# A change to a kernel

A Trainium2 kernel in raw Bass. Each change is traced through the code before it is run; then its result is given, and at the end why.

## The inputs

From the reference program:

~~~python
kernel_name = 'mk_adaln_ffn_d2_seqx_r8_81d26d'
~~~

The reference program's inputs, by name, type and shape:

~~~text
x: float32 [8, 128, 512]
itok_B_0_23: int32 [8]
itok_B_0_15: int32 [8]
L0_cond_W: float32 [512, 512]
L0_cond_b: float32 [512]
L0_cond_lora_As: float32 [32, 512, 16]
L0_cond_lora_Bs: float32 [32, 16, 512]
L0_ffn_A: float32 [4, 16, 512]
L0_ffn_B: float32 [4, 512, 16]
L0_ffn_Wr: float32 [4, 512]
L1_cond_weight: float32 [16, 512, 512]
L1_ffn_W_base: float32 [512, 512]
L1_ffn_b_base: float32 [512]
L1_ffn_W_gate: float32 [8, 512]
L1_ffn_A: float32 [8, 16, 512]
L1_ffn_B: float32 [8, 512, 16]
~~~

## The kernel

This version passes the check below. Parts that the changes do not touch are left out, as marked.

~~~python
import concourse.bass as bass
from concourse import mybir
from contextlib import ExitStack
def adaln_ffn_kernel(nc, xT_dram, xn_dram, head_dram, lora_dram, up0_dram, cond1_dram,
                     mix1_dram, up1_dram, bias1_dram, sidx_dram, slots_dram, out_dram):
    fp32 = mybir.dt.float32
    fp32r = mybir.dt.float32r
    i32 = mybir.dt.int32
    ALU = mybir.AluOpType
    ACT = mybir.ActivationFunctionType
    AX = mybir.AxisListType
    P = 128
    NB, T, D = out_dram.shape
    K = D // P
    E0 = 4
    E1 = 8
    R = 16
    U0 = E0 * R
    Q0 = E0 + U0
    Q1 = E1 + E1 * R
    M1 = Q1 + D
    OA = D // 2
    CA = Q1 + OA
    CB = D - OA
    NP = NB // 2
    NR = NB - 2
    WARM = 2
    LORA_SCALE = 2.0
    FFN0_SCALE = 4.0
    ctx = ExitStack()
    with ctx:
        def sb(name, shape, dt=fp32):
            return ctx.enter_context(nc.sbuf_tensor(name, shape, dt))
        def sem(name):
            return ctx.enter_context(nc.semaphore(name))
        xT = sb("xT", [P, NB, K, T])
        xn = sb("xn", [T, NB, D])
        C_BIAS = K * Q0
        C_ID = C_BIAS + K
        C_LOW0 = C_ID + P
        C_LOW1 = C_LOW0 + E0 * E0
        C_MINE = C_LOW1 + E1 * E1
        C_BASE = C_MINE + NB
# ... lines 44 to 46 left out
        ident = head[:, C_ID:C_LOW0]
# ... lines 48 to 51 left out
        sidx = sb("sidx", [P, 2], i32)
# ... lines 53 to 58 left out
        BROW = (2 * R, 0)
# ... lines 60 to 70 left out
        up0b = sb("up0b", [2 * U0, D], fp32r)
        biasf = sb("biasf", [2 * U0, D])
        mix1f = sb("mix1f", [P, K * M1])
        mix1h = sb("mix1h", [P, K * M1], fp32r)
        mix1l = sb("mix1l", [P, K * M1], fp32r)
        up1f = sb("up1f", [E1 * R, D])
        up1h = sb("up1h", [E1 * R, D], fp32r)
        up1l = sb("up1l", [E1 * R, D], fp32r)
        cond1f = [sb(f"cond1f{s}", [P, K, D]) for s in range(3)]
# ... lines 80 to 86 left out
        hw1 = [sb(f"hw1{s}", [T, E1 * R]) for s in range(2)]
        hw1Th = [sb(f"hw1Th{s}", [E1 * R, T], fp32r) for s in range(2)]
        hw1Tl = [sb(f"hw1Tl{s}", [E1 * R, T], fp32r) for s in range(2)]
        out_sb = [sb(f"out_sb{s}", [T, D]) for s in range(2)]
        def route_tiles(tag, nb, e):
            return {n: sb(f"{n}{tag}", [T, nb] + s) for n, s in dict(
                lg=[e], top=[1], low=[e], ex=[e], gt=[e, e], eq=[e, e], eqm=[e, e], ahead=[e, e],
                rank=[e], w=[e], total=[1], inv=[1], gate=[e]).items()}
        UNIT = [(0, 2), (2, NB)]
        r0 = [route_tiles(f"_0{u}", b1 - b0, E0) for u, (b0, b1) in enumerate(UNIT)]
        r1 = route_tiles("_1", 1, E1)
        def mix_part(t, part):
            at = t[:, 0:K * CA] if part == 0 else t[:, K * CA:K * M1]
            return at.rearrange("p (k n) -> p k n", k=K)
        bank = [ctx.enter_context(nc.psum_tensor(f"bank{i}", [P, 512], fp32)) for i in range(8)]
# ... lines 102 to 109 left out
        h0T_ps = bank[1][:, 0:T]
        hw0T_ps = [bank[3], bank[4], bank[7]]
        HWU = [(0, 2), (2, 6), (6, NB)]
        delta0_ps = [[bank[2], bank[3]], [bank[3], bank[7]], [bank[3], bank[7]], [bank[3], bank[3]]]
        y_ps = [bank[2] if b == 1 else bank[0] for b in range(NB)]
        yT_ps = bank[1]
        hw1T_ps = bank[2]
        outA_ps = [bank[5][:, 0:CA], bank[6][:, 0:CA]]
        outB_ps = [bank[4][:, 0:CB], bank[7][:, 0:CB]]
        sidx_in = sem("sidx_in")
        slots_in = sem("slots_in")
        idx_ready = sem("idx_ready")
        lora_in = sem("lora_in")
        HEAD = [(0, C_BASE + D), (C_BASE + D, C_BASE + 3 * D), (C_BASE + 3 * D, C_BASE + 4 * D)]
# ... lines 124 to 127 left out
        mix1_in = [sem(f"mix1_in{c}") for c in range(2)]
        up1_in = sem("up1_in")
        bias1_in = sem("bias1_in")
        cond1_in = [sem(f"cond1_in{s}") for s in range(3)]
        warm_zero = sem("warm_zero")
        pads_set = sem("pads_set")
# ... lines 134 to 157 left out
        hw0Tb_ready = sem("hw0Tb_ready")
# ... lines 159 to 161 left out
        bias1_hi = sem("bias1_hi")
        bias1_lo = sem("bias1_lo")
        delta0_done = sem("delta0_done")
        x1T_ready = sem("x1T_ready")
        mix1_hi = sem("mix1_hi")
        mix1_lo = [sem(f"mix1_lo{c}") for c in range(2)]
        up1_hi = sem("up1_hi")
        up1_lo = sem("up1_lo")
        cond1_hi = sem("cond1_hi")
        cond1_lo = sem("cond1_lo")
        x1_hi = sem("x1_hi")
        x1_lo = sem("x1_lo")
        yTf_ready = sem("yTf_ready")
        y_done = sem("y_done")
        y_ready = sem("y_ready")
# ... lines 177 to 184 left out
        hw1T_done = sem("hw1T_done")
        hw1T_hi = sem("hw1T_hi")
        hw1T_lo = sem("hw1T_lo")
        out_done = sem("out_done")
        out_ready = sem("out_ready")
        stored_last = [sem(f"stored_last{c}") for c in range(2)]
        stored = [sem(f"stored{s}") for s in range(2)]
        block = ctx.enter_context(nc.Block())
        @block.sync
        def _(sp):
            for c, (c0, c1) in enumerate(HEAD):
                sp.dma_start(head[:, c0:c1], head_dram[:, c0:c1]).then_inc(head_in[c], 16)
            def load_x(j):
                sp.dma_start(xT[:, 2 * j:2 * j + 2], xT_dram[:, 2 * j:2 * j + 2]).then_inc(x_in[j], 16)
            def load_xn(j):
                sp.dma_start(xn[:, 2 * j:2 * j + 2], xn_dram[:, 2 * j:2 * j + 2]).then_inc(xn_in[j], 16)
            def load_cond(b):
                s = sp.value_load(slots[0:1, b:b + 1], min_val=0, max_val=cond1_dram.shape[0] - 1)
                if b in (3, 4, 5):
                    sp.wait_ge(y_done, b - 2)
                elif b >= 6:
                    sp.wait_ge(cond1_lo, 2 * (b - 5))
                sp.dma_start(cond1f[b % 3][:], cond1_dram[bass.ds(s, 1)].rearrange("s p k n -> p (s k) n")
                             ).then_inc(cond1_in[b % 3], 16)
            def load_mix(c):
                cols = slice(0, K * CA) if c == 0 else slice(K * CA, K * M1)
                sp.dma_start(mix1f[:, cols], mix1_dram[:, cols]).then_inc(mix1_in[c], 16)
            load_x(0)
            sp.wait_ge(slots_in, 16)
            sp.wait_ge(idx_ready, 1)
            load_x(1)
            load_x(2)
            load_x(3)
            sp.dma_start(up0f[:], up0_dram).then_inc(up0_in, 16)
            load_cond(0)
            load_cond(1)
            load_mix(0)
            load_mix(1)
            load_cond(2)
            sp.dma_start(up1f[:], up1_dram).then_inc(up1_in, 16)
            sp.wait_ge(pads_set, 7)
            for row in (U0, U0 + 32):
                sp.dma_start(biasf[row:row + 1], bias1_dram).then_inc(bias1_in, 16)
            load_xn(0)
            load_cond(3)
            load_xn(1)
            load_cond(4)
            load_xn(2)
            load_cond(5)
            load_xn(3)
            load_cond(6)
            load_cond(7)
            sp.wait_ge(out_ready, 2 * NB - 1)
            sp.dma_start(out_dram[NB - 1, :, 0:OA], out_sb[1][:, 0:OA]).then_inc(stored_last[0], 16)
        @block.gpsimd
        def _(pool):
            TT = nc.gpsimd.tensor_tensor
            pool.wait_ge(idx_ready, 1)
            nc.gpsimd.indirect_dma_start(lora[:], None, lora_dram, bass.IndirectOffsetOnAxis(ap=idx[:, 0:1], axis=0)
                                         ).then_inc(lora_in, 16)
            for u in range(2):
                nc.gpsimd.memset(h0[u][:], 0.0).then_inc(pads_set, 1)
            pool.wait_ge(pads_set, 2)
            for u in range(2):
                nc.gpsimd.memset(h0[u][:, BROW[u] // R, 0:1], 1.0).then_inc(pads_set, 1)
            pool.wait_ge(pads_set, 4)
            nc.gpsimd.memset(biasf[U0:2 * U0], 0.0).then_inc(pads_set, 1)
            nc.gpsimd.memset(up0l[U0:2 * U0].bitcast(fp32), 0.0).then_inc(pads_set, 1)
            nc.gpsimd.memset(hw0Tb[U0:2 * U0].bitcast(fp32), 1.0).then_inc(pads_set, 1)
            pool.wait_ge(pads_set, 7)
            pool.wait_ge(up0_hi, 1)
            TT(up0l[0:U0], up0f[0:U0], up0h[0:U0].bitcast(fp32), ALU.subtract).then_inc(up0_lo, 1)
            TT(up0b[0:U0], up0f[0:U0], up0h[0:U0].bitcast(fp32), ALU.subtract).then_inc(up0b_lo, 1)
            pool.wait_ge(up0_lo, 1)
            pool.wait_ge(up0b_lo, 1)
            pool.wait_ge(hw0_ready, 6)
            for c in range(2):
                pool.wait_ge(mix1_hi, c + 1)
                half = slice(c * K // 2 * CA, (c + 1) * K // 2 * CA)
                TT(mix1l[:, half], mix1f[:, half], mix1h[:, half].bitcast(fp32), ALU.subtract).then_inc(mix1_lo[0], 1)
            pool.wait_ge(mix1_lo[0], 2)
            pool.wait_ge(hw0T_hi, 3)
            nc.gpsimd.tensor_copy(hw0Tb[0:U0], hw0T[0:U0]).then_inc(hw0Tb_ready, 1)
            pool.wait_ge(hw0Tb_ready, 1)
            pool.wait_ge(bias1_hi, 1)
            at = slice(U0 + 32, 2 * U0)
            TT(up0b[at], biasf[at], up0b[at].bitcast(fp32), ALU.subtract).then_inc(bias1_lo, 1)
            pool.wait_ge(bias1_lo, 1)
            pool.wait_ge(up1_hi, 1)
            TT(up1l[:], up1f[:], up1h[:].bitcast(fp32), ALU.subtract).then_inc(up1_lo, 1)
        @block.scalar
        def _(act):
            copy = nc.scalar.copy
            act.dma_start(sidx[:], sidx_dram).then_inc(sidx_in, 16)
            act.dma_start(slots[:], slots_dram).then_inc(slots_in, 16)
            def left_fold(c):
                src = fold_ps[c].rearrange("p k (a q) -> p k a q", a=1)
                ks = slice(2 * c, 2 * c + 2)
                act.wait_ge(fold_done, c + 1)
                copy(left[:, ks, 0:1, R:R + Q0], src).then_inc(left_first[c], 1)
                copy(left[:, ks, 1:NP, R:R + Q0], src.to_broadcast([P, 2, NP - 1, Q0])).then_inc(left_rest[c], 1)
            def h0_copy(u):
                b0, b1 = UNIT[u]
                act.wait_ge(x0_done, u + 1)
                act.wait_ge(pads_set, 4)
                for p in range(2):
                    copy(h0[u][:, b0 + p:b1:2], q0_ps[u][:, :, p * (R + 2 * Q0):p * (R + 2 * Q0) + R]
                         ).then_inc(h0_ready, 1)
            def h0T_copy(u):
                act.wait_ge(h0T_done, u + 1)
                copy(h0T[u][:], h0T_ps).then_inc(h0T_ready, 1)
            act.wait_ge(loraAT_done, 1)
            aT = loraAT_ps[:].rearrange("p (k j c r) -> p k j c r", k=K, j=NP, c=2)
            copy(left[:, :, :, 0:R], aT[:, :, :, 0]).then_inc(leftA_ready, 1)
            copy(left[:, :, :, R + Q0:], aT[:, :, :, 1]).then_inc(leftA_ready, 1)
            act.wait_ge(loraBT_done, 1)
            copy(loraBT[:], loraBT_ps[:].rearrange("p (k t) -> p k t", k=K)).then_inc(loraBT_ready, 1)
            left_fold(0)
            h0_copy(0)
            h0T_copy(0)
            act.wait_ge(up0_in, 16)
            copy(up0h[:], up0f[:]).then_inc(up0_hi, 1)
            def cond_hi(b, half):
                p = b % 2
                if half == 0:
                    act.wait_ge(cond1_in[b % 3], 16 * (b // 3 + 1))
                    if b >= 5:
                        act.wait_ge(y_done, b - 1)
                ks = slice(half * K // 2, (half + 1) * K // 2)
                copy(cond1h[p][:, ks], cond1f[b % 3][:, ks]).then_inc(cond1_hi, 1)
            def x_hi(b):
                p = b % 2
                act.wait_ge(x1T_ready, 4 + 2 * (b // 2))
                if b >= 5:
                    act.wait_ge(y_done, b - 1)
                copy(x1h[p][:], xT[:, b]).then_inc(x1_hi, 1)
            def exp0(u):
                act.wait_ge(low0_ready, u + 1)
                nc.scalar.activation(r0[u]["ex"][:], r0[u]["low"][:], ACT.Exp).then_inc(ex0_ready, 1)
            def hw0T_copy(c):
                b0, b1 = HWU[c]
                act.wait_ge(hw0T_done, c + 1)
                copy(hw0T[:, b0:b1], hw0T_ps[c][:, 0:(b1 - b0) * T].rearrange("p (b t) -> p b t", b=b1 - b0)
                     ).then_inc(hw0T_hi, 1)
            def mix_hi(cols):
                copy(mix1h[:, cols], mix1f[:, cols]).then_inc(mix1_hi, 1)
            def y_copy(b):
                act.wait_ge(y_done, b + 1)
                if b >= 2:
                    act.wait_ge(yT_done, b - 1)
                copy(y_sb[b % 2][:], y_ps[b][:]).then_inc(y_ready, 1)
            def yT_hi_copy(b):
                act.wait_ge(yT_done, b + 1)
                if b >= 3:
                    act.wait_ge(out_done, b - 1)
                copy(yTh[b % 2][:], yT_ps[:].rearrange("p (k t) -> p k t", k=K)).then_inc(yT_hi, 1)
            def yT_copy(b):
                act.wait_ge(yT_done, b + 1)
                copy(yTf, yT_ps[:].rearrange("p (k t) -> p k t", k=K)).then_inc(yTf_ready, 1)
            def exp1(b):
                act.wait_ge(low1_ready, b + 1)
                nc.scalar.activation(r1["ex"][:], r1["low"][:], ACT.Exp).then_inc(ex1_ready, 1)
            def hwT_hi(b):
                act.wait_ge(hw1T_done, b + 1)
                copy(hw1Th[b % 2][:], hw1T_ps[:, 0:T]).then_inc(hw1T_hi, 1)
            def store(b):
                act.wait_ge(out_ready, 2 * (b + 1))
                act.dma_start(out_dram[b], out_sb[b % 2][:]).then_inc(stored[b % 2], 16)
            exp0(0)
            hw0T_copy(0)
            h0_copy(1)
            h0T_copy(1)
            exp0(1)
            act.wait_ge(mix1_in[0], 16)
            mix_hi(slice(0, K // 2 * CA))
            y_copy(0)
            mix_hi(slice(K // 2 * CA, K * CA))
            yT_copy(0)
            hw0T_copy(1)
            hw0T_copy(2)
            act.wait_ge(mix1_in[1], 16)
            mix_hi(slice(K * CA, K * M1))
            y_copy(1)
            act.wait_ge(up1_in, 16)
            copy(up1h[:], up1f[:]).then_inc(up1_hi, 1)
            act.wait_ge(bias1_in, 32)
            copy(up0b[U0:2 * U0], biasf[U0:2 * U0]).then_inc(bias1_hi, 1)
            exp1(0)
            for b in range(1, NB - 2):
                x_hi(b + 2)
                cond_hi(b + 2, 0)
                hwT_hi(b - 1)
                yT_hi_copy(b)
                cond_hi(b + 2, 1)
                y_copy(b + 1)
                exp1(b)
                store(b - 1)
            hwT_hi(NB - 3)
            yT_hi_copy(NB - 2)
            y_copy(NB - 1)
# ... lines 385 to 398 left out
        def _(dve):
            TT = nc.vector.tensor_tensor
            nc.vector.memset(warm[:], 0.0).then_inc(warm_zero, 1)
            dve.wait_ge(sidx_in, 16)
            nc.vector.scalar_tensor_tensor(idx[:], sidx[:, 0:1], float(R), sidx[:, 1:2], ALU.mult, ALU.add
                                           ).then_inc(idx_ready, 1)
            dve.wait_ge(head_in[0], 16)
            nc.vector.tensor_copy(biasx[:], bias0.rearrange("p (k a) -> p k a", a=1)
                                  .to_broadcast([P, K, BROW[0] + 1])).then_inc(biasx_ready, 1)
            def left_fold(c):
                src = fold_ps[c].rearrange("p k (a q) -> p k a q", a=1)
                ks = slice(2 * c, 2 * c + 2)
                dve.wait_ge(fold_done, c + 1)
                nc.vector.tensor_copy(left[:, ks, 0:1, R:R + Q0], src).then_inc(left_first[c], 1)
                nc.vector.tensor_copy(left[:, ks, 1:NP, R:R + Q0], src.to_broadcast([P, 2, NP - 1, Q0])
                                      ).then_inc(left_rest[c], 1)
            left_fold(1)
            dve.wait_ge(loraq_done, 1)
            for b0, b1 in UNIT:
                nc.vector.scalar_tensor_tensor(
                    own_lora[:, b0:b1], loraq_ps.rearrange("p (a q) -> p a q", a=1).to_broadcast([P, b1 - b0, Q0]),
                    LORA_SCALE, mine[:, b0:b1].rearrange("p (b a) -> p b a", a=1).to_broadcast([P, b1 - b0, Q0]),
                    ALU.mult, ALU.mult).then_inc(own_ready, 1)
            dve.wait_ge(own_ready, 2)
            dve.wait_ge(biasq_done, 1)
            for row, (b0, b1) in zip(BROW, UNIT):
                nc.vector.tensor_copy(own_lora[row:row + 1, b0:b1], biasq_ps[row:row + 1]
                                      .rearrange("p (a q) -> p a q", a=1).to_broadcast([1, b1 - b0, Q0])
                                      ).then_inc(own_bias, 1)
            def route(r, logits, nb, e, low, chain, at, low_ready, ex_ready, b):
                def after(n):
                    dve.wait_ge(chain, at + n)
                lj = logits.rearrange("p b (a j) -> p b a j", a=1).to_broadcast([T, nb, e, e])
                le = logits.rearrange("p b (e a) -> p b e a", a=1).to_broadcast([T, nb, e, e])
# ... lines 433 to 440 left out
                nc.vector.reduce_max(r["top"][:].rearrange("p b a -> p (b a)"), logits, AX.X).then_inc(chain, 1)
                TT(r["gt"][:], lj, le, ALU.is_gt).then_inc(chain, 1)
                TT(r["eq"][:], lj, le, ALU.is_equal).then_inc(chain, 1)
                after(1)
                TT(r["low"][:], logits, r["top"][:].to_broadcast([T, nb, e]), ALU.subtract).then_inc(low_ready, 1)
                after(3)
                TT(nar(r["eqm"][:]), nar(r["eq"][:]), lowm, ALU.mult).then_inc(chain, 1)
                after(4)
                TT(r["ahead"][:], r["gt"][:], r["eqm"][:], ALU.add).then_inc(chain, 1)
                after(5)
                nc.vector.reduce_sum(r["rank"][:].rearrange("p b e -> p (b e)"),
                                     r["ahead"][:].rearrange("p b e j -> p (b e) j"), AX.X).then_inc(chain, 1)
                after(6)
                dve.wait_ge(ex_ready, b + 1)
                nc.vector.scalar_tensor_tensor(r["w"][:], r["rank"][:], 2.0, r["ex"][:], ALU.is_lt, ALU.mult
                                               ).then_inc(chain, 1)
# ... lines 457 to 461 left out
            def route0(u):
                chain = 11 * u
                b0, b1 = UNIT[u]
                nb = b1 - b0
                q = q0_ps[u][:, :, R:R + 2 * Q0].rearrange("p j (c q) -> p j c q", c=2)
                dve.wait_ge(q0_done, u + 1)
                nc.vector.tensor_copy(r0[u]["lg"][:].rearrange("p (j c) e -> p j c e", c=2), q[:, :, :, 0:E0]
                                      ).then_inc(route0_step, 1)
                route(r0[u], r0[u]["lg"][:], nb, E0, low0, route0_step, chain + 1, low0_ready, ex0_ready, u)
                nc.vector.scalar_tensor_tensor(r0[u]["gate"][:], r0[u]["w"][:], FFN0_SCALE,
                                               r0[u]["inv"][:].to_broadcast([T, nb, E0]),
                                               ALU.mult, ALU.mult).then_inc(route0_step, 1)
                dve.wait_ge(route0_step, chain + 11)
                for p in range(2):
                    if nb == 2:
                        TT(hw0[:, b0 + p].rearrange("p c (e r) -> p c e r", r=R),
                           q[:, 0, p, E0:Q0].rearrange("p (a e r) -> p a e r", a=1, r=R)
                           .to_broadcast([T, 2, E0, R]),
                           r0[u]["gate"][:, p].rearrange("p (a e d) -> p a e d", a=1, d=1)
                           .to_broadcast([T, 2, E0, R]), ALU.mult).then_inc(hw0_ready, 1)
                    else:
                        for c in range(2):
                            TT(hw0[:, b0 + p:b1:2, c].rearrange("p j (e r) -> p j e r", r=R),
                               q[:, :, p, E0:Q0].rearrange("p j (e r) -> p j e r", r=R),
                               r0[u]["gate"][:, p:nb:2].rearrange("p b (e a) -> p b e a", a=1)
                               .to_broadcast([T, nb // 2, E0, R]), ALU.mult).then_inc(hw0_ready, 1)
            def hw0T_low(c):
                b0, b1 = HWU[c]
                half = slice(U0, 2 * U0)
                dve.wait_ge(hw0T_hi, c + 1)
                TT(hw0T[half, b0:b1], hw0T_ps[c][half, 0:(b1 - b0) * T].rearrange("p (b t) -> p b t", b=b1 - b0),
                   hw0T[half, b0:b1].bitcast(fp32), ALU.subtract).then_inc(hw0T_lo, 1)
            def cond_lo(b, half):
                p = b % 2
                dve.wait_ge(cond1_hi, 2 * (b - 3) + half + 1)
                if half == 0 and b >= 5:
                    dve.wait_ge(y_done, b - 1)
                ks = slice(half * K // 2, (half + 1) * K // 2)
                TT(cond1l[p][:, ks], cond1f[b % 3][:, ks], cond1h[p][:, ks].bitcast(fp32), ALU.subtract
                   ).then_inc(cond1_lo, 1)
            def x_lo(b):
                p = b % 2
                dve.wait_ge(x1_hi, b - 2)
                if b >= 5:
                    dve.wait_ge(y_done, b - 1)
                TT(x1l[p][:], xT[:, b], x1h[p][:].bitcast(fp32), ALU.subtract).then_inc(x1_lo, 1)
            def delta_of(b, c):
                return delta0_ps[b // 2][c][:].rearrange("p (k b t) -> p k b t", k=2, b=2)
            def x1_early(b):
                for c in range(2):
                    dve.wait_ge(delta0_done, c + 1)
                    at = xT[:, b, 2 * c:2 * c + 2]
                    TT(at, delta_of(b, c)[:, :, b], at, ALU.add).then_inc(x1T_ready, 1)
            def x1_half(j, c):
                dve.wait_ge(delta0_done, 2 * j + c + 1)
                at = xT[:, 2 * j:2 * j + 2, 2 * c:2 * c + 2].rearrange("p b k t -> p k b t")
                TT(at, delta_of(2 * j, c), at, ALU.add).then_inc(x1T_ready, 1)
            def x1_pair(j):
                for c in range(2):
                    x1_half(j, c)
            def hwT_lo(b):
                dve.wait_ge(hw1T_hi, b + 1)
                TT(hw1Tl[b % 2][:], hw1T_ps[:, 0:T], hw1Th[b % 2][:].bitcast(fp32), ALU.subtract).then_inc(hw1T_lo, 1)
            def finish(b):
                p = b % 2
                dve.wait_ge(out_done, b + 1)
                if p == 0:
                    dve.wait_ge(xn_in[b // 2], 16)
                if b >= 2:
                    dve.wait_ge(stored[p], 16 * (b // 2))
                TT(out_sb[p][:, 0:OA], outA_ps[p][:, Q1:CA], xn[:, b, 0:OA], ALU.add).then_inc(out_ready, 1)
                if b == NB - 1:
                    dve.wait_ge(out_done, b + 2)
                TT(out_sb[p][:, OA:D], outB_ps[p], xn[:, b, OA:D], ALU.add).then_inc(out_ready, 1)
            ROUTE1 = 10
            def yT_low(b):
                dve.wait_ge(yT_hi, b)
                TT(yTl[b % 2][:], yT_ps[:].rearrange("p (k t) -> p k t", k=K), yTh[b % 2][:].bitcast(fp32),
                   ALU.subtract).then_inc(yT_lo, 1)
            def route1(b):
                p = b % 2
                dve.wait_ge(q1_done, b + 1)
                nc.vector.tensor_copy(r1["lg"][:, 0], outA_ps[p][:, 0:E1]).then_inc(route1_step, 1)
                route(r1, r1["lg"][:], 1, E1, low1, route1_step, ROUTE1 * b + 1, low1_ready, ex1_ready, b)
                if b >= 2:
                    dve.wait_ge(hw1T_done, b - 1)
                nc.vector.scalar_tensor_tensor(
                    hw1[p][:].rearrange("p (e r) -> p e r", r=R),
                    outA_ps[p][:, E1:Q1].rearrange("p (e r) -> p e r", r=R), r1["inv"][:, 0],
                    r1["w"][:].rearrange("p a e -> p e a").to_broadcast([T, E1, R]), ALU.mult, ALU.mult
                    ).then_inc(hw1_ready, 1)
            route0(0)
            hw0T_low(0)
            x1_early(0)
            x1_early(1)
            route0(1)
            hw0T_low(1)
            hw0T_low(2)
            x1_pair(1)
            route1(0)
            dve.wait_ge(mix1_hi, 3)
            tail = slice(K * CA, K * M1)
            TT(mix1l[:, tail], mix1f[:, tail], mix1h[:, tail].bitcast(fp32), ALU.subtract).then_inc(mix1_lo[1], 1)
            x1_pair(2)
            for b in range(1, NB - 2):
                cond_lo(b + 2, 0)
                hwT_lo(b - 1)
                yT_low(b)
                cond_lo(b + 2, 1)
                x_lo(b + 2)
                finish(b - 1)
                route1(b)
                if b < 3:
                    x1_half(3, b - 1)
            hwT_lo(NB - 3)
            yT_low(NB - 2)
            finish(NB - 3)
            yT_low(NB - 1)
            route1(NB - 2)
            hwT_lo(NB - 2)
            route1(NB - 1)
            hwT_lo(NB - 1)
            finish(NB - 2)
            finish(NB - 1)
        @block.tensor
        def _(pe):
            mm = nc.tensor.matmul
# ... lines 589 to 592 left out
            for k in range(K):
                last = mm(biasq_ps, biasx[:, k], probe0[:, k], start=k == 0, stop=k == K - 1)
            last.then_inc(biasq_done, 1)
            def fold_chunk(kf):
                pe.wait_ge(head_in[(0, 1, 1, 2)[kf]], 16)
                for kc in range(K):
                    last = mm(fold_ps[kc // 2][:, kc % 2], base0[:, kf, kc * P:(kc + 1) * P], probe0[:, kf],
                              start=kf == 0 and kc % 2 == 0, stop=kf == K - 1, skip_group_check=True)
                    if kf == K - 1 and kc % 2:
                        last.then_inc(fold_done, 1)
            def q0_batch(b, ks=range(K)):
                u = 0 if b < 2 else 1
                at = slice(0, R + Q0) if b % 2 == 0 else slice(R, R + Q0 + R)
                to = slice(0, R + Q0) if b % 2 == 0 else slice(R + Q0, W0)
                pe.wait_ge(x_in[b // 2], 16)
                for k in ks:
                    pe.wait_ge((left_rest if u else left_first)[k // 2], 1)
                    last = mm(q0_ps[u][:, (b - UNIT[u][0]) // 2, to], xT[:, b, k], left[:, k, b // 2, at],
                              start=k == 0 and b == UNIT[u][0], stop=False, skip_group_check=True)
                return last
            def h0_transpose(u):
                pe.wait_ge(h0_ready, 2 * (u + 1))
                nc.tensor.transpose(h0T_ps, h0[u][:].rearrange("p b r -> p (b r)"), ident).then_inc(h0T_done, 1)
            def q0_lora(u):
                b0, b1 = UNIT[u]
                pe.wait_ge(own_bias, 2)
                pe.wait_ge(h0T_ready, u + 1)
                mm(q0_ps[u][:, :, R:R + 2 * Q0], h0T[u][:], own_lora[:, b0:b1], start=False, stop=True,
                   skip_group_check=True).then_inc(q0_done, 1)
            def hw0_transpose(c):
                b0, b1 = HWU[c]
                pe.wait_ge(hw0_ready, 6 if c else 2)
                for b in range(b0, b1):
                    m = nc.tensor.transpose(hw0T_ps[c][:, (b - b0) * T:(b - b0 + 1) * T],
                                            hw0[:, b].rearrange("p c n -> p (c n)"), ident)
                m.then_inc(hw0T_done, 1)
            def delta0_half(j, c):
                pe.wait_ge(hw0T_lo, (1, 2, 2, 3)[j])
                pe.wait_ge(up0_lo, 1)
                pe.wait_ge(pads_set, 7)
                if j == 1:
                    if c == 0:
                        pe.wait_ge(x1T_ready, 4)
                    else:
                        pe.wait_ge(hw0T_lo, 3)
                elif j == 2:
                    pe.wait_ge(x1T_ready, 4 + c + 1)
                elif j == 3:
                    pe.wait_ge(x1T_ready, 4 + 2 + 1 + 2 * c)
                for k in (2 * c, 2 * c + 1):
                    ps = delta0_ps[j][c][:, k % 2 * 2 * T:(k % 2 + 1) * 2 * T]
                    cols = slice(k * P, (k + 1) * P)
                    mm(ps, up0h[:, cols], hw0T[:, 2 * j:2 * j + 2], start=True, stop=False)
                    last = mm(ps, up0l[:, cols], hw0T[:, 2 * j:2 * j + 2], start=False, stop=True)
                last.then_inc(delta0_done, 1)
            def y_plain(b, half):
                if half == 0:
                    pe.wait_ge(cond1_in[b], 16)
                    if b >= 2:
                        pe.wait_ge(y_ready, b)
                    if b == 1:
                        pe.wait_ge(x1T_ready, 4)
                pe.wait_ge(x1T_ready, 2 * b + half + 1 if b < 2 else 5 + half)
                for k in range(half * K // 2, (half + 1) * K // 2):
                    last = mm(y_ps[b][:], xT[:, b, k], cond1f[b][:, k], start=k == 0, stop=k == K - 1)
                if half:
                    last.then_inc(y_done, 1)
            def y_product(b, half):
                p = b % 2
                if half == 0:
                    pe.wait_ge(y_ready, b)
                    pe.wait_ge(x1_lo, b - 2)
                    pe.wait_ge(cond1_lo, 2 * (b - 2))
                    for k in range(K):
                        mm(y_ps[b][:], x1h[p][:, k], cond1h[p][:, k], start=k == 0, stop=False)
                    for k in range(K // 2):
                        mm(y_ps[b][:], x1h[p][:, k], cond1l[p][:, k], start=False, stop=False)
                else:
                    for k in range(K):
                        mm(y_ps[b][:], x1l[p][:, k], cond1h[p][:, k], start=False, stop=False)
                    for k in range(K // 2, K):
                        last = mm(y_ps[b][:], x1h[p][:, k], cond1l[p][:, k], start=False, stop=k == K - 1)
                    last.then_inc(y_done, 1)
            def hw_transpose(b):
                pe.wait_ge(hw1_ready, b + 1)
                if b == 0:
                    pe.wait_ge(y_ready, 2)
                if b >= 1:
                    pe.wait_ge(hw1T_lo, b)
                nc.tensor.transpose(hw1T_ps[:, 0:T], hw1[b % 2][:], ident).then_inc(hw1T_done, 1)
            def out_parts(b):
                return (outA_ps[b % 2][:, Q1:CA], slice(0, OA)), (outB_ps[b % 2], slice(OA, D))
            def add_delta0(b, parts=(0, 1)):
                if b == 0:
                    pe.wait_ge(hw0Tb_ready, 1)
                    pe.wait_ge(up0b_lo, 1)
                    pe.wait_ge(bias1_lo, 1)
                    pe.wait_ge(pads_set, 7)
                for ps, cols in [out_parts(b)[i] for i in parts]:
                    mm(ps, hw0T[:, b], up0h[:, cols], start=False, stop=False, skip_group_check=True)
                    mm(ps, hw0Tb[:, b], up0b[:, cols], start=False, stop=False, skip_group_check=True)
            def low_rank(b, each=False):
                p = b % 2
                if b == 0:
                    pe.wait_ge(up1_lo, 1)
                pe.wait_ge(hw1T_lo, b + 1)
                for ps, cols in out_parts(b):
                    mm(ps, hw1Th[p][:], up1h[:, cols], start=False, stop=False, skip_group_check=True)
                    mm(ps, hw1Th[p][:], up1l[:, cols], start=False, stop=False, skip_group_check=True)
                    m = mm(ps, hw1Tl[p][:], up1h[:, cols], start=False, stop=True, skip_group_check=True)
                    if each:
                        m.then_inc(out_done, 1)
                if not each:
                    m.then_inc(out_done, 1)
            def y_transpose(b):
                pe.wait_ge(y_ready, b + 1)
                if b == 1:
                    pe.wait_ge(yTf_ready, 1)
                if b >= 2:
                    pe.wait_ge(yT_lo, b - 1)
                for k in range(K):
                    m = nc.tensor.transpose(yT_ps[:, k * T:(k + 1) * T], y_sb[b % 2][:, k * P:(k + 1) * P], ident)
                m.then_inc(yT_done, 1)
            def mix_chunk(b, part, k):
                ps = (outA_ps, outB_ps)[part][b % 2]
                h, l = mix_part(mix1h, part), mix_part(mix1l, part)
                mm(ps, yTh[b % 2][:, k], h[:, k], start=k == 0, stop=False, skip_group_check=True)
                mm(ps, yTh[b % 2][:, k], l[:, k], start=False, stop=False, skip_group_check=True)
                return mm(ps, yTl[b % 2][:, k], h[:, k], start=False, stop=k == K - 1, skip_group_check=True)
            def mix_plain(b, part):
                ps = (outA_ps, outB_ps)[part][b % 2]
                for k in range(K):
                    m = mm(ps, yTf[:, k], mix_part(mix1f, part)[:, k], start=k == 0, stop=k == K - 1,
                           skip_group_check=True)
                return m
            def banks_free(b):
                if b >= 2:
                    pe.wait_ge(out_ready, 2 * (b - 1))
            def mix_first(b, amid=None):
                pe.wait_ge(yT_lo, b)
                banks_free(b)
                for k in range(K):
                    if k == K // 2 and amid:
                        amid()
                    m = mix_chunk(b, 0, k)
                m.then_inc(q1_done, 1)
            def mix_second(b):
                for k in range(K):
                    mix_chunk(b, 1, k)
# ... lines 742 to 745 left out
            for k in range(K):
                last = nc.tensor.transpose(loraAT_ps[:, k * P:(k + 1) * P], lora[:, k * P:(k + 1) * P], ident)
            last.then_inc(loraAT_done, 1)
            for k in range(K):
                last = nc.tensor.transpose(loraBT_ps[:, k * P:(k + 1) * P], lora[:, D + k * P:D + (k + 1) * P], ident)
            last.then_inc(loraBT_done, 1)
            fold_chunk(3)
            pe.wait_ge(loraBT_ready, 1)
            for k in range(K):
                last = mm(loraq_ps, loraBT[:, k], probe0[:, k], start=k == 0, stop=k == K - 1)
            last.then_inc(loraq_done, 1)
            pe.wait_ge(leftA_ready, 2)
            for half in (range(0, 2), range(2, 4)):
                for b in range(2):
                    last = q0_batch(b, half)
            last.then_inc(x0_done, 1)
            q0_batch(2, range(0, 2))
            h0_transpose(0)
# ... lines 764 to 782 left out
            pe.wait_ge(yTf_ready, 1)
            pe.wait_ge(mix1_in[0], 16)
            mix_plain(0, 0).then_inc(q1_done, 1)
            for c in range(2):
                delta0_half(1, c)
            pe.wait_ge(hw0T_lo, 3)
            pe.wait_ge(mix1_in[1], 16)
            mix_plain(0, 1)
            for c in range(2):
                delta0_half(2, c)
            for b in range(1, NB - 2):
                if b == 1:
                    y_plain(2, 0)
                else:
                    y_product(b + 1, 0)
                hw_transpose(b - 1)
                y_transpose(b)
                if b == 1:
                    y_plain(2, 1)
                else:
                    y_product(b + 1, 1)
                add_delta0(b - 1)
                low_rank(b - 1)
                if b == 1:
                    delta0_half(3, 0)
                    pe.wait_ge(mix1_lo[0], 2)
                    pe.wait_ge(mix1_lo[1], 1)
                if b == 2:
                    delta0_half(3, 1)
                mix_first(b)
                mix_second(b)
            y_product(NB - 1, 0)
            hw_transpose(NB - 3)
            y_transpose(NB - 2)
            y_product(NB - 1, 1)
            add_delta0(NB - 3)
            low_rank(NB - 3)
# ... lines 820 to 829 left out
            m.then_inc(q1_done, 1)
            mix_second(NB - 2)
            hw_transpose(NB - 2)
            mix_second(NB - 1)
            add_delta0(NB - 2)
            low_rank(NB - 2)
            add_delta0(NB - 1, (1,))
            hw_transpose(NB - 1)
            add_delta0(NB - 1, (0,))
            low_rank(NB - 1, each=True)
def kernel(x, itok_B_0_23, itok_B_0_15, L0_cond_W, L0_cond_b, L0_cond_lora_As, L0_cond_lora_Bs, L0_ffn_A, L0_ffn_B,
           L0_ffn_Wr, L1_cond_weight, L1_ffn_W_base, L1_ffn_b_base, L1_ffn_W_gate, L1_ffn_A, L1_ffn_B):
    import numpy as np
    import concourse.bacc as bacc
    from concourse import mybir
    from concourse.bass_utils import run_bass_kernel_spmd
    P = 128
    def rows(a):
        a = np.asarray(a)
        n, d = a.shape
        return np.ascontiguousarray(a.T.reshape(d // P, P, n).transpose(1, 0, 2))
    x = np.asarray(x)
    NB, T, D = x.shape
    K = D // P
    W = np.asarray(L0_cond_W)
    As, Bs = np.asarray(L0_cond_lora_As), np.asarray(L0_cond_lora_Bs)
    S, _, R = As.shape
    A0, B0, Wr = np.asarray(L0_ffn_A), np.asarray(L0_ffn_B), np.asarray(L0_ffn_Wr)
    A1, B1, Wg = np.asarray(L1_ffn_A), np.asarray(L1_ffn_B), np.asarray(L1_ffn_W_gate)
    V = np.asarray(L1_cond_weight)
    E0, E1 = Wr.shape[0], Wg.shape[0]
    CA = E1 + E1 * R + D // 2
    def lower(e):
        return np.tile(np.tril(np.ones((e, e), np.float32), -1).reshape(1, e * e), (P, 1))
    mix = rows(np.concatenate([Wg, A1.reshape(E1 * R, D), np.asarray(L1_ffn_W_base)]))
    arrays = {
        "xT": x.reshape(NB, T, K, P).transpose(3, 0, 2, 1),
        "xn": x.transpose(1, 0, 2),
        "head": np.concatenate([rows(np.concatenate([Wr, A0.reshape(E0 * R, D)])).reshape(P, -1),
                                np.asarray(L0_cond_b).reshape(K, P).T, np.eye(P, dtype=np.float32),
                                lower(E0), lower(E1), np.repeat(np.eye(NB, dtype=np.float32), R, 0),
                                W.reshape(K, P, D).transpose(1, 0, 2).reshape(P, K * D)], 1),
        "lora": np.concatenate([As.transpose(0, 2, 1), Bs], 2).reshape(S * R, 2 * D),
        "up0": np.tile(B0.transpose(0, 2, 1).reshape(E0 * R, D), (2, 1)),
        "cond1": V.transpose(0, 2, 1).reshape(V.shape[0], K, P, D).transpose(0, 2, 1, 3),
        "mix1": np.concatenate([mix[:, :, :CA].reshape(P, -1), mix[:, :, CA:].reshape(P, -1)], 1),
        "up1": B1.transpose(0, 2, 1).reshape(E1 * R, D),
        "bias1": np.asarray(L1_ffn_b_base).reshape(1, D),
        "sidx": np.stack([np.repeat(np.asarray(itok_B_0_23), R), np.tile(np.arange(R), NB)], 1).astype(np.int32),
        "slots": np.asarray(itok_B_0_15).reshape(1, NB).astype(np.int32),
    }
    nc = bacc.Bacc("TRN2", target_bir_lowering=False, num_devices=1)
    ins, args = {}, []
    for name, a in arrays.items():
        a = np.ascontiguousarray(a)
        ins[f"{name}_dram"] = a
        args.append(nc.dram_tensor(f"{name}_dram", a.shape, mybir.dt.from_np(a.dtype), kind="ExternalInput").ap())
    args.append(nc.dram_tensor("out_dram", (NB, T, D), mybir.dt.float32, kind="ExternalOutput").ap())
    adaln_ffn_kernel(nc, *args)
    r = run_bass_kernel_spmd(nc, [ins], core_ids=[0])
    return r.results[0]["out_dram"]
~~~

## The check

Each version is built for the chip and then run in the instruction-level simulator with its race detector on. The run must end, and the outputs must be finite and agree with the reference within bounds. A version can fail by a data race, a semaphore race, a deadlock, NaN or inf, wrong values, a read of memory that it has not written, or a refusal by the build. The simulator fills memory that was never written with NaN and refuses most reads of bytes that still belong to an earlier tile. The race detector takes semaphore waits and drains, with what follows from them, as order. Queue order serves between TensorE's matmuls and transposes, except in the row-tile case below; on another engine it does not order a compute instruction's write after an earlier compute instruction's read, whatever the distance. It also counts as data races, when nothing orders them, two engines on one PSUM bank and 32-partition quadrant, reads included; two matmuls from different row tiles of one tiling mode into one bank and quadrant; and two Pool instructions in which different Q7 cores both read or both write the same 16 partitions, the cores being counted from each operand's start partition. A wait on an engine's compute instruction covers its earlier compute instructions. Most reads of SBUF or PSUM bytes last written under another tensor's name are refused, padding included.

## Change 1, to the kernel above

~~~diff
--- before.py
+++ after.py
@@ -25,6 +25,7 @@
     NP = NB // 2
     NR = NB - 2
     WARM = 2
+    FIRST = 3
     LORA_SCALE = 2.0
     FFN0_SCALE = 4.0
     ctx = ExitStack()
@@ -113,7 +114,7 @@
         delta0_ps = [[bank[2], bank[3]], [bank[3], bank[7]], [bank[3], bank[7]], [bank[3], bank[3]]]
         y_ps = [bank[2] if b == 1 else bank[0] for b in range(NB)]
         yT_ps = bank[1]
-        hw1T_ps = bank[2]
+        hw1T_ps = [bank[2][:, 0:T] if b < NB - 1 else bank[0][:, 0:T] for b in range(NB)]
         outA_ps = [bank[5][:, 0:CA], bank[6][:, 0:CA]]
         outB_ps = [bank[4][:, 0:CB], bank[7][:, 0:CB]]
         sidx_in = sem("sidx_in")
@@ -192,6 +193,7 @@
         block = ctx.enter_context(nc.Block())
         @block.sync
         def _(sp):
+            sp.dma_start(sidx[:], sidx_dram).then_inc(sidx_in, 16)
             for c, (c0, c1) in enumerate(HEAD):
                 sp.dma_start(head[:, c0:c1], head_dram[:, c0:c1]).then_inc(head_in[c], 16)
             def load_x(j):
@@ -200,31 +202,31 @@
                 sp.dma_start(xn[:, 2 * j:2 * j + 2], xn_dram[:, 2 * j:2 * j + 2]).then_inc(xn_in[j], 16)
             def load_cond(b):
                 s = sp.value_load(slots[0:1, b:b + 1], min_val=0, max_val=cond1_dram.shape[0] - 1)
-                if b in (3, 4, 5):
+                if 3 <= b < FIRST + 3:
                     sp.wait_ge(y_done, b - 2)
-                elif b >= 6:
-                    sp.wait_ge(cond1_lo, 2 * (b - 5))
+                elif b >= FIRST + 3:
+                    sp.wait_ge(cond1_lo, 2 * (b - 2 - FIRST))
                 sp.dma_start(cond1f[b % 3][:], cond1_dram[bass.ds(s, 1)].rearrange("s p k n -> p (s k) n")
                              ).then_inc(cond1_in[b % 3], 16)
             def load_mix(c):
                 cols = slice(0, K * CA) if c == 0 else slice(K * CA, K * M1)
                 sp.dma_start(mix1f[:, cols], mix1_dram[:, cols]).then_inc(mix1_in[c], 16)
+            sp.wait_ge(pads_set, 1)
             load_x(0)
-            sp.wait_ge(slots_in, 16)
-            sp.wait_ge(idx_ready, 1)
             load_x(1)
             load_x(2)
             load_x(3)
             sp.dma_start(up0f[:], up0_dram).then_inc(up0_in, 16)
+            sp.wait_ge(slots_in, 16)
             load_cond(0)
+            sp.dma_start(up1f[:], up1_dram).then_inc(up1_in, 16)
+            sp.wait_ge(pads_set, 7)
+            for row in (U0, U0 + 32):
+                sp.dma_start(biasf[row:row + 1], bias1_dram).then_inc(bias1_in, 16)
             load_cond(1)
             load_mix(0)
             load_mix(1)
             load_cond(2)
-            sp.dma_start(up1f[:], up1_dram).then_inc(up1_in, 16)
-            sp.wait_ge(pads_set, 7)
-            for row in (U0, U0 + 32):
-                sp.dma_start(biasf[row:row + 1], bias1_dram).then_inc(bias1_in, 16)
             load_xn(0)
             load_cond(3)
             load_xn(1)
@@ -257,6 +259,13 @@
             TT(up0b[0:U0], up0f[0:U0], up0h[0:U0].bitcast(fp32), ALU.subtract).then_inc(up0b_lo, 1)
             pool.wait_ge(up0_lo, 1)
             pool.wait_ge(up0b_lo, 1)
+            pool.wait_ge(up1_hi, 1)
+            TT(up1l[:], up1f[:], up1h[:].bitcast(fp32), ALU.subtract).then_inc(up1_lo, 1)
+            pool.wait_ge(up1_lo, 1)
+            pool.wait_ge(bias1_hi, 1)
+            at = slice(U0 + 32, 2 * U0)
+            TT(up0b[at], biasf[at], up0b[at].bitcast(fp32), ALU.subtract).then_inc(bias1_lo, 1)
+            pool.wait_ge(bias1_lo, 1)
             pool.wait_ge(hw0_ready, 6)
             for c in range(2):
                 pool.wait_ge(mix1_hi, c + 1)
@@ -265,17 +274,9 @@
             pool.wait_ge(mix1_lo[0], 2)
             pool.wait_ge(hw0T_hi, 3)
             nc.gpsimd.tensor_copy(hw0Tb[0:U0], hw0T[0:U0]).then_inc(hw0Tb_ready, 1)
-            pool.wait_ge(hw0Tb_ready, 1)
-            pool.wait_ge(bias1_hi, 1)
-            at = slice(U0 + 32, 2 * U0)
-            TT(up0b[at], biasf[at], up0b[at].bitcast(fp32), ALU.subtract).then_inc(bias1_lo, 1)
-            pool.wait_ge(bias1_lo, 1)
-            pool.wait_ge(up1_hi, 1)
-            TT(up1l[:], up1f[:], up1h[:].bitcast(fp32), ALU.subtract).then_inc(up1_lo, 1)
         @block.scalar
         def _(act):
             copy = nc.scalar.copy
-            act.dma_start(sidx[:], sidx_dram).then_inc(sidx_in, 16)
             act.dma_start(slots[:], slots_dram).then_inc(slots_in, 16)
             def left_fold(c):
                 src = fold_ps[c].rearrange("p k (a q) -> p k a q", a=1)
@@ -308,14 +309,14 @@
                 p = b % 2
                 if half == 0:
                     act.wait_ge(cond1_in[b % 3], 16 * (b // 3 + 1))
-                    if b >= 5:
+                    if b >= FIRST + 2:
                         act.wait_ge(y_done, b - 1)
                 ks = slice(half * K // 2, (half + 1) * K // 2)
                 copy(cond1h[p][:, ks], cond1f[b % 3][:, ks]).then_inc(cond1_hi, 1)
             def x_hi(b):
                 p = b % 2
                 act.wait_ge(x1T_ready, 4 + 2 * (b // 2))
-                if b >= 5:
+                if b >= FIRST + 2:
                     act.wait_ge(y_done, b - 1)
                 copy(x1h[p][:], xT[:, b]).then_inc(x1_hi, 1)
             def exp0(u):
@@ -346,36 +347,38 @@
                 nc.scalar.activation(r1["ex"][:], r1["low"][:], ACT.Exp).then_inc(ex1_ready, 1)
             def hwT_hi(b):
                 act.wait_ge(hw1T_done, b + 1)
-                copy(hw1Th[b % 2][:], hw1T_ps[:, 0:T]).then_inc(hw1T_hi, 1)
+                copy(hw1Th[b % 2][:], hw1T_ps[b]).then_inc(hw1T_hi, 1)
             def store(b):
                 act.wait_ge(out_ready, 2 * (b + 1))
                 act.dma_start(out_dram[b], out_sb[b % 2][:]).then_inc(stored[b % 2], 16)
             exp0(0)
             hw0T_copy(0)
-            h0_copy(1)
-            h0T_copy(1)
-            exp0(1)
-            act.wait_ge(mix1_in[0], 16)
-            mix_hi(slice(0, K // 2 * CA))
-            y_copy(0)
-            mix_hi(slice(K // 2 * CA, K * CA))
-            yT_copy(0)
-            hw0T_copy(1)
-            hw0T_copy(2)
-            act.wait_ge(mix1_in[1], 16)
-            mix_hi(slice(K * CA, K * M1))
-            y_copy(1)
             act.wait_ge(up1_in, 16)
             copy(up1h[:], up1f[:]).then_inc(up1_hi, 1)
             act.wait_ge(bias1_in, 32)
             copy(up0b[U0:2 * U0], biasf[U0:2 * U0]).then_inc(bias1_hi, 1)
+            h0_copy(1)
+            h0T_copy(1)
+            exp0(1)
+            y_copy(0)
+            act.wait_ge(mix1_in[0], 16)
+            mix_hi(slice(0, K // 2 * CA))
+            mix_hi(slice(K // 2 * CA, K * CA))
+            yT_copy(0)
+            act.wait_ge(mix1_in[1], 16)
+            mix_hi(slice(K * CA, K * M1))
+            hw0T_copy(1)
+            hw0T_copy(2)
+            y_copy(1)
             exp1(0)
             for b in range(1, NB - 2):
-                x_hi(b + 2)
-                cond_hi(b + 2, 0)
+                if b + 2 >= FIRST:
+                    x_hi(b + 2)
+                    cond_hi(b + 2, 0)
                 hwT_hi(b - 1)
                 yT_hi_copy(b)
-                cond_hi(b + 2, 1)
+                if b + 2 >= FIRST:
+                    cond_hi(b + 2, 1)
                 y_copy(b + 1)
                 exp1(b)
                 store(b - 1)
@@ -493,16 +496,16 @@
                    hw0T[half, b0:b1].bitcast(fp32), ALU.subtract).then_inc(hw0T_lo, 1)
             def cond_lo(b, half):
                 p = b % 2
-                dve.wait_ge(cond1_hi, 2 * (b - 3) + half + 1)
-                if half == 0 and b >= 5:
+                dve.wait_ge(cond1_hi, 2 * (b - FIRST) + half + 1)
+                if half == 0 and b >= FIRST + 2:
                     dve.wait_ge(y_done, b - 1)
                 ks = slice(half * K // 2, (half + 1) * K // 2)
                 TT(cond1l[p][:, ks], cond1f[b % 3][:, ks], cond1h[p][:, ks].bitcast(fp32), ALU.subtract
                    ).then_inc(cond1_lo, 1)
             def x_lo(b):
                 p = b % 2
-                dve.wait_ge(x1_hi, b - 2)
-                if b >= 5:
+                dve.wait_ge(x1_hi, b - FIRST + 1)
+                if b >= FIRST + 2:
                     dve.wait_ge(y_done, b - 1)
                 TT(x1l[p][:], xT[:, b], x1h[p][:].bitcast(fp32), ALU.subtract).then_inc(x1_lo, 1)
             def delta_of(b, c):
@@ -521,7 +524,7 @@
                     x1_half(j, c)
             def hwT_lo(b):
                 dve.wait_ge(hw1T_hi, b + 1)
-                TT(hw1Tl[b % 2][:], hw1T_ps[:, 0:T], hw1Th[b % 2][:].bitcast(fp32), ALU.subtract).then_inc(hw1T_lo, 1)
+                TT(hw1Tl[b % 2][:], hw1T_ps[b], hw1Th[b % 2][:].bitcast(fp32), ALU.subtract).then_inc(hw1T_lo, 1)
             def finish(b):
                 p = b % 2
                 dve.wait_ge(out_done, b + 1)
@@ -555,20 +558,25 @@
             x1_early(0)
             x1_early(1)
             route0(1)
+            dve.wait_ge(mix1_hi, 3)
+            tail = slice(K * CA, K * M1)
+            TT(mix1l[:, tail], mix1f[:, tail], mix1h[:, tail].bitcast(fp32), ALU.subtract).then_inc(mix1_lo[1], 1)
             hw0T_low(1)
             hw0T_low(2)
             x1_pair(1)
             route1(0)
-            dve.wait_ge(mix1_hi, 3)
-            tail = slice(K * CA, K * M1)
-            TT(mix1l[:, tail], mix1f[:, tail], mix1h[:, tail].bitcast(fp32), ALU.subtract).then_inc(mix1_lo[1], 1)
-            x1_pair(2)
             for b in range(1, NB - 2):
-                cond_lo(b + 2, 0)
+                if b > 1 and b + 2 >= FIRST:
+                    cond_lo(b + 2, 0)
                 hwT_lo(b - 1)
                 yT_low(b)
-                cond_lo(b + 2, 1)
-                x_lo(b + 2)
+                if b == 1:
+                    x1_pair(2)
+                    if b + 2 >= FIRST:
+                        cond_lo(b + 2, 0)
+                if b + 2 >= FIRST:
+                    cond_lo(b + 2, 1)
+                    x_lo(b + 2)
                 finish(b - 1)
                 route1(b)
                 if b < 3:
@@ -578,8 +586,8 @@
             finish(NB - 3)
             yT_low(NB - 1)
             route1(NB - 2)
+            route1(NB - 1)
             hwT_lo(NB - 2)
-            route1(NB - 1)
             hwT_lo(NB - 1)
             finish(NB - 2)
             finish(NB - 1)
@@ -647,22 +655,22 @@
                 last.then_inc(delta0_done, 1)
             def y_plain(b, half):
                 if half == 0:
-                    pe.wait_ge(cond1_in[b], 16)
+                    pe.wait_ge(cond1_in[b % 3], 16 * (b // 3 + 1))
                     if b >= 2:
                         pe.wait_ge(y_ready, b)
                     if b == 1:
                         pe.wait_ge(x1T_ready, 4)
-                pe.wait_ge(x1T_ready, 2 * b + half + 1 if b < 2 else 5 + half)
+                pe.wait_ge(x1T_ready, 2 * b + half + 1 if b < 2 else 2 * (b // 2) + 3 + half)
                 for k in range(half * K // 2, (half + 1) * K // 2):
-                    last = mm(y_ps[b][:], xT[:, b, k], cond1f[b][:, k], start=k == 0, stop=k == K - 1)
+                    last = mm(y_ps[b][:], xT[:, b, k], cond1f[b % 3][:, k], start=k == 0, stop=k == K - 1)
                 if half:
                     last.then_inc(y_done, 1)
             def y_product(b, half):
                 p = b % 2
                 if half == 0:
                     pe.wait_ge(y_ready, b)
-                    pe.wait_ge(x1_lo, b - 2)
-                    pe.wait_ge(cond1_lo, 2 * (b - 2))
+                    pe.wait_ge(x1_lo, b - FIRST + 1)
+                    pe.wait_ge(cond1_lo, 2 * (b - FIRST + 1))
                     for k in range(K):
                         mm(y_ps[b][:], x1h[p][:, k], cond1h[p][:, k], start=k == 0, stop=False)
                     for k in range(K // 2):
@@ -677,9 +685,11 @@
                 pe.wait_ge(hw1_ready, b + 1)
                 if b == 0:
                     pe.wait_ge(y_ready, 2)
-                if b >= 1:
+                if 1 <= b < NB - 1:
                     pe.wait_ge(hw1T_lo, b)
-                nc.tensor.transpose(hw1T_ps[:, 0:T], hw1[b % 2][:], ident).then_inc(hw1T_done, 1)
+                if b == NB - 1:
+                    pe.wait_ge(y_ready, NB)
+                nc.tensor.transpose(hw1T_ps[b], hw1[b % 2][:], ident).then_inc(hw1T_done, 1)
             def out_parts(b):
                 return (outA_ps[b % 2][:, Q1:CA], slice(0, OA)), (outB_ps[b % 2], slice(OA, D))
             def add_delta0(b, parts=(0, 1)):
@@ -791,14 +801,14 @@
             for c in range(2):
                 delta0_half(2, c)
             for b in range(1, NB - 2):
-                if b == 1:
-                    y_plain(2, 0)
+                if b + 1 < FIRST:
+                    y_plain(b + 1, 0)
                 else:
                     y_product(b + 1, 0)
                 hw_transpose(b - 1)
                 y_transpose(b)
-                if b == 1:
-                    y_plain(2, 1)
+                if b + 1 < FIRST:
+                    y_plain(b + 1, 1)
                 else:
                     y_product(b + 1, 1)
                 add_delta0(b - 1)
@@ -833,9 +843,8 @@
             mix_second(NB - 1)
             add_delta0(NB - 2)
             low_rank(NB - 2)
-            add_delta0(NB - 1, (1,))
             hw_transpose(NB - 1)
-            add_delta0(NB - 1, (0,))
+            add_delta0(NB - 1)
             low_rank(NB - 1, each=True)
 def kernel(x, itok_B_0_23, itok_B_0_15, L0_cond_W, L0_cond_b, L0_cond_lora_As, L0_cond_lora_Bs, L0_ffn_A, L0_ffn_B,
            L0_ffn_Wr, L1_cond_weight, L1_ffn_W_base, L1_ffn_b_base, L1_ffn_W_gate, L1_ffn_A, L1_ffn_B):
~~~

### Trace

**Step 1. The diff, hunk by hunk.**
- `FIRST = 3` is a new constant.
- `hw1T_ps` becomes a list: bank 2 for b = 0..6 and bank 0 for b = 7.
- SP now issues the `sidx` load first, waits on `pads_set` instead of `idx_ready`, and issues `up1` and bias earlier. `load_cond` is rewritten with FIRST.
- Pool moves the `up1l` and `up0b[at]` subtractions ahead of the `mix1l` halves. `hw0Tb` becomes last.
- ACT loses the `sidx` load, moves the `up1h` and bias copies earlier, and moves `mix_hi` of the tail before `hw0T_copy(1)`.
- DVE moves the `mix1l` tail earlier and `x1_pair(2)` into trip b=1 after `yT_low(1)`. `route1(7)` now precedes `hwT_lo(6)`.
- PE generalises `y_plain`/`y_product`. `hw_transpose(7)` waits on `y_ready` 8, and `add_delta0(7)` is whole and comes after it.

**Step 2. The numbers.** `lora` has 8·16 = 128 rows, so NB = 8. A delta view "k b t" with k=2, b=2 fills 512 columns, so T = 128. `ident` and `sidx` are consistent with this. The banks of `outB_ps` are 4 (even b) and 7 (odd b). `delta0_ps[2]` is `[bank[3], bank[7]]`.

**Step 3. FIRST formulas.** `load_cond`: b = 3,4,5 wait on `y_done` b-2, and b = 6 waits on `cond1_lo` 2·(6-2-3) = 2, the old 2·(b-5). `x_lo(3)` waits on `x1_hi` 1, as before. `y_product(3)` waits on `x1_lo` 1 and `cond1_lo` 2, and `y_product(7)` on 5 and 10, again as before. `y_plain(2, half)` waits on `x1T_ready` 2·1+3+half, which is 5 then 6. Every value is the same.

**Step 4. Start-up: can SP stall for ever?** `sp.wait_ge(pads_set, 1)` needs Pool's first memset, which needs `idx_ready`, which needs `sidx_in` 16. The `sidx` load is now SP's first instruction, ahead of that wait, so the chain runs. `slots` is still waited on before `value_load`. Bias rows are loaded after `pads_set` 7, hence after the `biasf` memset. Pool reaches 7 without SP's later loads, so there is no cycle.

**Step 5. ACT and Pool reordering.** ACT's `up1_in` and `bias1_in` waits depend only on SP items that need nothing from ACT. Pool's `wait_ge(up1_hi, 1)` and `wait_ge(bias1_hi, 1)` are met by copies that precede `h0_copy(1)`. `up0b[96:128]` is read after `bias1_hi`. Pool neighbours are separated by `up1_lo`, `bias1_lo` and `mix1_lo[0]` waits, so different cores do not overlap.

**Step 6. DVE now waits on `mix1_hi` 3 before `hw0T_low(1)`. Cycle?** ACT must first pass `exp0(1)` (DVE's `route0(1)`, earlier), `y_copy(0)` and `yT_copy(0)`. In the passing code ACT ran `yT_copy(0)` before `hw0T_copy(1)`, and DVE's `hw0T_low(1)` needed the latter. PE therefore reaches `y_transpose(0)` with nothing from DVE beyond `route0(1)`, whatever the omitted PE lines are. `mix1_in[1]` comes from SP without compute waits. No cycle.

**Step 7. The tail: bank 0 for b = 7.** `y_copy(7)` reads bank 0. `hw_transpose(7)` waits on `y_ready` 8, so the write follows it. ACT and DVE readers follow `hw1T_done` 8 and `hw1T_hi` 8. Bank 2, which `hwT_lo(6)` reads, is no longer rewritten. Closed.

**Step 8. `route1(7)` right after `route1(6)`.** Part of `route` is left out. From the printed part, `lg` and `top` readers of trip 6 are covered by `after(3)` and the `ex_ready` 7 wait. `w` of trip 7 is written after `after(1)` of that trip, which covers the earlier `hw1` instruction. `q1_done` 8 must be the printed `m.then_inc`: no later one exists. It precedes `hw_transpose(6)`, so `route1(7)` does not wait on `hwT_lo(6)`. `add_delta0(7)` writes bank 6 after `hw1_ready` 8. Closed.

**Step 9. `x1_pair(2)` moved behind `yT_low(1)`. Which waits relied on its old place?** `x1T_ready` counts: the early ones give 4, pair 1 gives 5 and 6, pair 2 gives 7 (bank 3) and 8 (bank 7), and `x1_half(3, 0)` gives 9.
`x1_half(2, 1)` reads `delta_of(4, 1)`, which is bank 7, columns 0..511, and then increments to 8. PE users of these banks after `delta0_half(2, 1)`:
- `delta0_half(3, 0)` writes bank 3 after waiting on 4+2+1 = 7. Bank 3 is covered.
- `mix_second(1)` in the same trip writes `outB_ps[1]`, which is `bank[7][:, 0:CB]`, starting with `start=k == 0`.

**Step 10. Does anything order `mix_second(1)` after `x1_half(2, 1)`?** PE waits up to it in trip b=1, besides `cond1_in[2]` 16, `hw0T_lo` 3 and `up0_lo` 1:
- `x1T_ready` 5 and 6, `y_ready` 2, `hw1_ready` 1 and `yTf_ready`;
- `hw0Tb_ready`, `up0b_lo`, `bias1_lo`, `pads_set`, `up1_lo` and `hw1T_lo` 1;
- `x1T_ready` 7, `mix1_lo[0]` 2 and `mix1_lo[1]` 1;
- `yT_lo` 1 in `mix_first(1)`.

`banks_free(1)` waits on nothing, and `mix_second` has no wait. Of the DVE ones, the latest is `x1T_ready` 7, raised by `x1_half(2, 0)`, one instruction before the reader of bank 7. None reaches 8.
Before the change, `x1_pair(2)` preceded `yT_low(1)`, so `yT_lo` 1 covered both halves. Now `yT_low(1)` comes first and covers neither. ACT offers no detour: its first wait that covers `x1_half(2, 1)` is that of `exp1(1)` in trip 1, and PE waits on nothing that ACT raises after it before `mix_second(1)`.

**Step 11. The consequence.** PE writes bank 7 on all quadrants while DVE's read of the same columns is unordered. It is a write after read on the same bytes. The Trainium skill's page "PSUM — Partial Sum Buffer" also calls a TensorE write beside a VectorE read on one bank and quadrant a collision. In time PE has the `mix_first(1)` matmuls in between, so values may well survive, but the detector takes only waits and drains, with what follows from them, as order.

**Step 12. Remaining places.** `delta0_half(3, 1)` in b=2 waits on 9, which covers pair 2. `cond_lo(3, 0)` after `x1_pair(2)` needs only `cond1_hi` 1. `x_hi(3)` needs 6, given by pair 1. No deadlock appears.

**Step 13. Forecast.** The one fault found is the unordered pair of `x1_half(2, 1)` reading bank 7 and `mix_second(1)` writing it. It is missing from the semaphore graph on every schedule. A data race is the expected first failure.

Verdict before the run: it fails with a data race (chance of passing: 4 in 100).

### Result

The version failed with a data race.

~~~text
PsumBankConflict: PSUM bank conflict (core 0): PE WRITE(bank7) and the earlier DVE READ(bank7) both use PSUM bank 7, partitions 0-31, and nothing orders them: the earlier instruction is DVE instruction #65 and engine PE is only synchronized with DVE instructions through #64.
Prior Instruction I-518 : DVE TensorTensor wait:S[delta0_done]>=6 out=[dt.float32@xT_set+2304:[[4096, 128], [128, 2], [512, 2], [1, 128]]] in=[dt.float32@bank7_set:[[512, 128], [1, 512]], dt.float32@xT_set+2304:[[4096, 128], [128, 2], [512, 2], [1, 128]]] op=AluOpType.add  update:S[x1T_ready]++1
Current Instruction I-1063 :  PE Matmult out=[dt.float32@bank7_set:[[512, 128], [1, 256]]] in=[dt.float32r@mix1h_set+1568:[[2592, 128], [1, 256]], dt.float32r@yTh1_set:[[512, 128], [1, 128]]] start_tensor_calc=True stop_tensor_calc=False tile_size=(128, 128) tile_position=(0, 0) 
~~~

## Trying a fix

Steps 9 to 11 found this fault. I-518 is `x1_half(2, 1)`, DVE #65, with `delta0_done` 6. I-1063 is the first `mix_second(1)` matmul, on `yTh1` and 256 columns of bank 7. PE knows DVE only through #64, which is `x1_half(2, 0)`. A wait for `x1T_ready` 8 is missing.

~~~diff
--- before.py
+++ after.py
@@ -821,4 +821,6 @@
                     delta0_half(3, 1)
                 mix_first(b)
+                if b == 1:
+                    pe.wait_ge(x1T_ready, 8)
                 mix_second(b)
             y_product(NB - 1, 0)
~~~

`x1T_ready` reaches 8 exactly when `x1_half(2, 1)` completes, so bank 7 is free before `mix_second(1)`. That instruction needs only `delta0_done` 6 and `yT_low(1)`, whose PE producers come earlier, so no deadlock arises. The ninth increment is DVE work ordered after the eighth, so the count is safe. The reordered tail and start-up, partly resting on left-out lines, carry the remaining risk of a fault hidden behind this one. Chance of passing: 90 in 100.

The patched version passed the check.

The patched version passed, so the added wait closes the pair and no fault hid behind it in the simulator; it was not run on a chip. It cures the fault. `x1T_ready` 8 is raised by the reader itself, the earliest increment that covers it, so it gives up only the start of `mix_second(1)` beside that read. The change is kept whole; no hunk was run alone. The printed code shows no second place to mend.

## Why change 1 failed

The deciding rule comes from the check: two engines on one PSUM bank and quadrant need an order made of semaphore waits or drains. Before the change `x1_pair(2)` stood before the loop, so `yT_lo` 1, awaited in `mix_first(1)`, covered both halves.

The Trainium skill's PSUM page says that the hardware does not arbitrate: an overlap raises `PSUM_COLLISION` and mostly spoils the colliding reads. On a chip the result would be at risk whenever the two meet.

The trace in hindsight. The forecast of the trace was right, and steps 9 and 10 decided it. Two side remarks are false, neither of them about the fault. Step 5 says that the SP items behind `up1_in` and `bias1_in` need nothing from ACT, but SP first waits on `slots_in`, which ACT's `slots` load raises; ACT issues that load as its first instruction, so nothing stalls. Step 6 says that `mix1_in[1]` comes from SP without compute waits, but SP now passes `pads_set` 1 and 7 before `load_mix(1)`; these are Pool memsets, which step 4 showed to be reached.

Step 8 rested partly on left-out `route` and PE lines. Step 6 argued around left-out PE lines from the old order of `yT_copy(0)` and `hw0T_copy(1)`. The patched version keeps both of those changes, so its pass settles them for the simulator, along with the start-up chain of step 4 and the bank 0 transpose of step 7. The trace named no second fault, and none appeared.

To carry over. When a PSUM reader is moved behind an instruction whose semaphore another engine awaits, recount what each of that engine's waits still covers, separately for every bank the moved block reads. Here the wait for the first half did not cover the second half's bank.
